# A change to a kernel

A Trainium2 kernel in raw Bass. Each change is traced through the code before it is run; then its result is given, and at the end why.

## The inputs

From the reference program:

~~~python
kernel_name = 'mk_conv_preact_d4_conv_nchw384_r2_411509'
~~~

The reference program's inputs, by name, type and shape:

~~~text
x: float32 [16, 192, 32, 32]
L0_conv_qkv_w: float32 [576, 192]
L0_conv_proj_w: float32 [192, 192]
L0_conv_proj_b: float32 [192]
L1_conv_x_proj_weight: float32 [4, 38, 192]
L1_conv_dt_projs_weight: float32 [4, 192, 6]
L1_conv_dt_projs_bias: float32 [4, 192]
L1_conv_A_logs: float32 [768, 16]
L1_conv_Ds: float32 [768]
L1_conv_ln_weight: float32 [192]
L1_conv_ln_bias: float32 [192]
L2_conv_weight: float32 [192, 1, 3, 3]
L2_conv_bias: float32 [192]
L3_conv_in_proj_w: float32 [844, 192]
L3_conv_conv_w: float32 [448, 1, 3, 3]
L3_conv_conv_b: float32 [448]
L3_conv_dt_bias: float32 [12]
L3_conv_A_log: float32 [12]
L3_conv_D: float32 [12]
L3_conv_norm_w: float32 [384]
L3_conv_norm_b: float32 [384]
L3_conv_out_proj_w: float32 [192, 384]
~~~

## The kernel

This version passes the check below. Parts that the changes do not touch are left out, as marked.

~~~python
from contextlib import ExitStack
import concourse.bass as bass
from concourse import mybir
F32 = mybir.dt.float32
BF16 = mybir.dt.bfloat16
ALU = mybir.AluOpType
ACT = mybir.ActivationFunctionType
AX = mybir.AxisListType
B, C, H, W = 16, 192, 32, 32
L = H * W
HALF = 512
CT = [128, C - 128]
HEADS, DH = 6, 32
K, N, R = 4, 16, 6
TOP = 30
NH, HP, NS = 12, 32, 32
DI = NH * HP
ZT = DI // 128
Q = 128
NCH = L // Q
# ... lines 21 to 27 left out
def consts():
# ... lines 29 to 35 left out
    sel_y = (np.arange(128)[:, None, None] // 8 + 16 * np.arange(2)[None, :, None]
# ... lines 37 to 57 left out
def build(nc, x, out, wqk, wv, wp, pb, xpw, dtw, dtb, alog, ds, lnw, lnb, cw, cb, wz, wx, wdt,
          mcw, mcb, dtb3, alog3, d3, nw, nb, wo, ident, group, ones, sel_y_, upper, head_blocks,
          sel_head, mask, n_batch=B):
    ctx = ExitStack()
# ... lines 62 to 67 stand in the diff
            sems.append(s)
            return s
# ... lines 70 to 74 left out
        sel_y = sb("sel_y", [128, 2, 32])
# ... lines 76 to 109 left out
        X = sb("X", [128, 2, L])
        XI = sb("XI", [128, 2, L])
# ... lines 112 to 116 left out
        arena = sb("arena", [128, WORDS])
        used = [0]
        def area(shape, dt=F32):
            n = 1
            for s in shape:
                n *= s
            words = n if dt == F32 else (n + 1) // 2
            v = arena[:, used[0]:used[0] + words]
            used[0] += words
            assert used[0] <= WORDS, used[0]
            if dt != F32:
                v = v.bitcast(dt)
            if len(shape) > 1:
                names = "abcd"[:len(shape)]
                v = v.rearrange(f"p ({' '.join(names)}) -> p {' '.join(names)}",
                                **{n_: s for n_, s in zip(names[1:], shape[1:])})
            return v
        ps = [ctx.enter_context(nc.psum_tensor(f"ps{i}", [128, L], F32)) for i in range(4)]
        dt_d = nc.dram_tensor("scan_dt", [n_batch + 1, K, C, L], F32).ap()
        du_d = nc.dram_tensor("scan_dtu", [n_batch + 1, K, C, L], F32).ap()
        bc_d = nc.dram_tensor("scan_bc", [n_batch + 1, 2, 2 * 2 * N, L], F32).ap()
        x1_d = nc.dram_tensor("after_attention", [n_batch + 1, C, L], F32).ap()
        xn_d = nc.dram_tensor("scan_source", [n_batch + 1, C, L], F32).ap()
# ... lines 140 to 149 left out
        used[0] = 0
        mask_f = area([128])
        selhead_f = area([DI])
        with nc.Block() as block:
# ... lines 154 to 169 left out
            for g in range(2):
                for i in range(2):
                    at = 2 * N * i
                    two(w_xp[:, :, g, at:at + N], xpw[:, 2 * g, 16 * i:16 * i + N])
                    two(w_xp[:, :, g, at + N:at + 2 * N], xpw[:, 2 * g + 1, 16 * i:16 * i + N])
                    at = 2 * 2 * N + R * i
# ... lines 176 to 207 left out
            def load(queue, part, done):
                for dst, src in part:
# ... lines 210 to 213 left out
                    queue.dma_start(dst, src).then_inc(done, 16)
            @block.sync
            def _(sp):
# ... lines 217 to 224 left out
            def _(pool):
# ... lines 226 to 228 left out
            def _(act):
# ... lines 230 to 237 left out
            def _(dve):
# ... lines 239 to 243 left out
                for e in range(2):
                    nc.vector.memset(v_one[64 * e + DH:64 * e + DH + 1, :], 1.0).then_inc(s_w, 1)
# ... lines 246 to 284 left out
        def norm_var(dve, u):
# ... lines 286 to 289 left out
            nc.vector.tensor_tensor(g_t[:, :, 1], g_t[:, :, 1], g_t[:, :, 2], ALU.add).then_inc(g_dve, 1)
# ... lines 291 to 297 left out
        def norm_writes(m, writes, x_in=X, rows_of=CT):
            for t, n in enumerate(rows_of):
                src, dst = (v.rearrange("p (h w) -> p h w", w=W) if len(v.shape) == 2 else v
                            for v in (x_in[0:n, t, :], writes(t, n)))
                rows = slice(H // 2 * m, H // 2 * (m + 1))
                nc.vector.tensor_scalar(dst[:, rows, :], src[:, rows, :], g_t[0:n, t, 0:1], g_t[0:n, t, 2:3],
                                        ALU.subtract, ALU.mult).then_inc(g_xn, 1)
# ... lines 305 to 312 left out
        def norm_pe(pe, u):
            pe.wait_ge(g_stat, u + 1)
            for t in range(2):
                for s, m in enumerate(CT):
                    mm = nc.tensor.matmul(ps[0][:, 8 * t:8 * t + 3], c_group[0:m, s, 128 * t:128 * t + 128],
                                          g_mv[0:m, s, :], start=(s == 0), stop=(s == 1))
            mm.then_inc(g_sum, 1)
        def norm_act(act, u):
# ... lines 321 to 335 stand in the diff
        QQ = area([3, L])
        KK = area([3, L])
        QR = QQ.bitcast(BF16).rearrange("p t (l f) -> p t l f", f=2)[:, :, :, 1]
        KR = KK.bitcast(BF16).rearrange("p t (l f) -> p t l f", f=2)[:, :, :, 1]
        V = area([NCH, HEADS, 64])
        MXH = area([HEADS * NCH, 2], BF16)
        MX = area([HEADS * NCH], BF16)
# ... lines 343 to 346 left out
        PAIRS = HEADS // 2
        used[0] = at_front
        XT = area([2, L])
        XD = area([2, L])
# ... lines 351 to 356 stand in the diff
        a_vc = sem("attn_v_copied")
        a_s = sem("attn_rough_scores_ready")
        a_m = sem("attn_half_row_max_ready")
        a_mx = sem("attn_row_max_ready")
        a_r = sem("attn_max_rows_ready")
        a_rc = sem("attn_max_rows_copied")
        a_one = sem("attn_ones_set")
        a_st = sem("attn_scores_ready")
        a_e = sem("attn_exp_ready")
# ... lines 366 to 382 left out
        m_wd = [sem(f"scan_dt_in_dram_{u}") for u in range(6)]
        m_wu = [sem(f"scan_dtu_in_dram_{u}") for u in range(6)]
# ... lines 385 to 395 stand in the diff
            for t, (at, pitch) in enumerate(UNITS):
                if 0 <= hs - at < 16 * pitch and (hs - at) % pitch == 0:
                    return t, (hs - at) // pitch
# ... lines 399 to 405 stand in the diff
            for t, (at, pitch) in enumerate(UNITS):
                for m in range(2):
                    if hs == at + 8 * pitch * (m + 1) + 1:
# ... lines 409 to 413 left out
        def front_sp(sp, image):
            for hs in range(HS):
                if hs == 0:
# ... lines 417 to 432 stand in the diff
                    s, v = u // 3, u % 3
                    if hs == DT_END[u] + 1:
                        sp.wait_ge(m_dt, u + 1)
                        if v < 2:
                            sp.dma_start(dt_d[image, s + 2 * v, 0:128, :], DT[:, u % 4, :]).then_inc(m_wd[u], 16)
# ... lines 438 to 441 left out
                    if hs == DT_END[u] + 2:
                        sp.wait_ge(m_du, u + 1)
                        if v < 2:
                            sp.dma_start(du_d[image, s + 2 * v, 0:128, :], DU[:, u % 3, :]).then_inc(m_wu[u], 16)
# ... lines 446 to 457 left out
        def front_pool(pool):
            for hs in range(HS):
                if hs == 0:
                    pool.memset(V[:, :, :, DH:64], 1.0).then_inc(a_one, 1)
                for u in range(6):
                    if hs == DT_END[u] + 1:
                        pool.wait_ge(m_dt, u + 1)
                        if u >= 3:
                            pool.wait_ge(m_t, 2)
                            pool.wait_ge(m_wu[u - 3], 16 if u < 5 else 32)
                        pool.tensor_tensor(DU[:, u % 3, :], DT[:, u % 4, :], source(u), ALU.mult).then_inc(m_du, 1)
                yield
        def front_pe(pe):
# ... lines 471 to 479 left out
            def values(v):
                if v < 3:
                    pe.wait_ge(a_qkc, 10 + v)
                else:
                    pe.wait_ge(a_vc, 1)
                for j in (2 * v, 2 * v + 1):
                    for c, m in enumerate(CT):
                        mm = nc.tensor.matmul(bank(v % 3)[:, 256 * (j % 2):256 * (j % 2) + C],
                                              XN[0:m, c, Q * j:Q * j + Q], w_v[0:m, c, :],
                                              start=(c == 0), stop=(c == 1))
                mm.then_inc(a_v, 1)
            def rough(t, r):
# ... lines 492 to 522 stand in the diff
                    r = slice(64 * e, 64 * e + DH + 1)
                    nc.tensor.matmul(bank(e), KK[r, t, Q * j:Q * j + Q], QQ[r, t, HALF * m:HALF * m + HALF],
                                     start=True, stop=True).then_inc(a_st, 1)
            def head_sums(t, k):
                j, u = k % 8, 16 * t + k
                pe.wait_ge(a_e, 2 * u + 2)
# ... lines 529 to 536 left out
            def project_out(m):
                pe.wait_ge(a_o, 10 + 2 * m)
                if m == 0:
                    pe.wait_ge(a_e, 96)
# ... lines 541 to 547 left out
            def lowered(s, h):
                if s == 0:
                    pe.wait_ge(g_xn, 4 + 2 * (h + 1))
                else:
                    pe.wait_ge(m_t, 2)
                for c, m in enumerate(CT):
                    mm = nc.tensor.matmul(bank(2 * s + h)[0:XDW, :], w_xp[0:m, c, s, :],
                                          (XN, XT)[s][0:m, c, HALF * h:HALF * h + HALF],
                                          start=(c == 0), stop=(c == 1))
                mm.then_inc(m_xd, 1)
            def steps_of(u):
# ... lines 559 to 562 left out
                for h in range(2):
                    mm = nc.tensor.matmul(bank(2 * (u % 2) + h), w_dt[RP:XDW, s, v, :],
                                          XD[RP:XDW, s, HALF * h:HALF * h + HALF], start=True, stop=True)
                mm.then_inc(m_dtp, 1)
            for hs in range(HS):
                if hs == 5:
                    norm_pe(pe, 0)
                if 10 <= hs < 22:
# ... lines 571 to 597 stand in the diff
                yield
        def front_act(act):
            for hs in range(HS):
                if hs == 7:
                    norm_act(act, 0)
                if 11 <= hs < 23:
# ... lines 604 to 606 left out
                    if k == 0:
                        nc.scalar.activation(QQ[:, t, HALF * h:HALF * h + HALF], bank(n % 3), ACT.Copy).then_inc(a_qkc, 1)
                    else:
                        nc.scalar.activation(KK[:, t, HALF * h:HALF * h + HALF], bank(n % 3), ACT.Identity,
                                             bias=v_one[:]).then_inc(a_qkc, 1)
                if 23 <= hs < 27:
                    v = hs - 23
                    act.wait_ge(a_v, v + 1)
# ... lines 615 to 628 stand in the diff
                    act.wait_ge(a_pv, 8 * w + 8)
                    if w > 0:
                        act.wait_ge(a_o, 2 * w)
                    nc.scalar.activation(OC[:, :], bank(2), ACT.Copy).then_inc(a_oc, 1)
                t, k = unit_at(hs)
                if t is not None:
                    u = 16 * t + k
                    if u >= 2:
                        act.wait_ge(a_pv, u - 1)
                    for e in range(2):
# ... lines 639 to 653 stand in the diff
                for u in range(6):
                    if hs == DT_AT[u] + 1:
# ... lines 656 to 669 left out
        def front_dve(dve):
            def add(m):
                cols = slice(HALF * m, HALF * m + HALF)
                for o in range(2):
                    dve.wait_ge(a_p, 2 * m + o + 1)
                    nc.vector.scalar_tensor_tensor(XI[:, o, cols], bank((3, 0, 1, 2)[2 * m + o]), v_pb[:, o:o + 1],
                                                   XI[:, o, cols], ALU.add, ALU.add).then_inc(a_x, 1)
            def normalised(t, n):
                return XN[0:n, t, :]
            for hs in range(HS):
                if hs == 4:
                    dve.wait_ge(s_x, 48)
                    norm_sums(dve, 0, XI)
                if hs == 6:
                    norm_var(dve, 0)
                if hs == 8:
# ... lines 686 to 708 stand in the diff
                        for e in range(2):
                            h, r = 2 * t + e, 64 * e
                            nc.vector.tensor_tensor(OA[DH * (h % 4):DH * (h % 4) + DH, h // 4, HALF * m:HALF * m + HALF],
                                                    OC[r:r + 32, :], RD[r + 32:r + 64, :], ALU.mult).then_inc(a_o, 1)
                if hs == 143:
                    add(0)
# ... lines 715 to 731 stand in the diff
                        if u >= 4:
# ... lines 733 to 736 left out
                    if hs == DT_END[u]:
# ... lines 738 to 741 left out
        m_bl = [sem(f"scan_b_block_loaded_{k}") for k in range(K)]
        m_cb = [sem(f"scan_c_block_loaded_{k}") for k in range(K)]
        m_dtl = [sem(f"scan_dt_block_loaded_{i}") for i in range(DTR)]
        m_dul = [sem(f"scan_dtu_block_loaded_{i}") for i in range(DUR)]
        m_ya = sem("scan_source_loaded")
        m_xr = sem("after_attention_loaded")
        m_da = sem("scan_decay")
# ... lines 749 to 751 left out
        m_hc = sem("scan_product")
        m_y = sem("scan_products_summed")
        m_ev = sem("scan_group_taken")
        m_mu = sem("scan_mean_ready")
        m_ce = sem("scan_centred")
        m_sq = sem("scan_squares_ready")
        m_va = sem("scan_var_ready")
        m_sd = sem("scan_std_ready")
        m_rs = sem("scan_rstd_ready")
# ... lines 761 to 766 stand in the diff
            for k in (s, s + 2):
                RUNS.append((len(STEPS), k))
                for r in range(2):
                    for q in range(4 if c == 0 else 2):
                        for f in range(2):
                            STEPS.append((g, k, 8 * c + 2 * q + r, q, r, f))
        NSTEP = len(STEPS)
        GROUP_END = [max(i for i, st in enumerate(STEPS) if st[0] == g) for g in range(4)]
# ... lines 775 to 780 left out
        def wait_inputs(eng, i):
            if inputs_by_pool(i):
                eng.wait_ge(m_bup, inputs_by_pool(i))
            if inputs_by_vector(i):
                eng.wait_ge(m_buv, inputs_by_vector(i))
        def wait_input(eng, i):
            if on_pool(i):
                eng.wait_ge(m_bup, inputs_by_pool(i))
# ... lines 789 to 815 stand in the diff
                    pe.wait_ge(ready, 4 if src is YA else 2 + each * h)
                    for c, m in enumerate(CT):
# ... lines 818 to 887 stand in the diff
                nc.scalar.activation(ps[2][:], dtr[:, i // 2 % DTR, :], ACT.Exp,
                                     scale=v_na[:, at:at + 1]).then_inc(m_da, 1)
            decay(0)
            for i in range(NSTEP):
                next(front)
                if i + 1 < NSTEP:
                    decay(i + 1)
                next(front)
            halves = [slice(HALF * h, HALF * h + HALF) for h in range(2)]
            for h in range(2):
                for c, m in enumerate(CT):
                    act.wait_ge(m_ce, 2 * h + c + 1)
                    nc.scalar.activation(SQR[0:m, c, halves[h]], YA[0:m, c, halves[h]], ACT.Square).then_inc(m_sq, 1)
            for h in range(2):
                act.wait_ge(m_va, h + 1)
                nc.scalar.activation(RSTD[:, halves[h]], ps[1][:, halves[h]], ACT.Ln, bias=v_eps5[:]).then_inc(m_sd, 1)
            for h in range(2):
                act.wait_ge(m_sd, h + 1)
                nc.scalar.activation(RSTD[:, halves[h]], RSTD[:, halves[h]], ACT.Exp, scale=-0.5).then_inc(m_rs, 1)
            for h in range(2):
                for c, m in enumerate(CT):
# ... lines 909 to 922 stand in the diff
                c = g % 2
                n = CT[c]
                if g < 2:
                    dve.wait_ge(m_ya, 32)
                    nc.vector.scalar_tensor_tensor(YA[0:n, c, :], YA[0:n, c, :], v_dsum[0:n, c:c + 1], ps[3][0:n, :],
                                                   ALU.mult, ALU.add).then_inc(m_ev, 1)
                else:
                    dve.wait_ge(m_ev, g - 1)
                    y = YA[0:n, c, :].rearrange("p (h w) -> p h w", w=W)
                    nc.vector.tensor_tensor(y, y, ps[3][0:n, :].rearrange("p (w h) -> p h w", h=H),
                                            ALU.add).then_inc(m_ev, 1)
            for i in range(NSTEP):
                _, k, _, _, _, _ = STEPS[i]
                next(front)
                wait_input(dve, i)
                dve.wait_ge(m_da, i + 1)
                o = slice(None, None, -1) if k >= 2 else slice(None)
                nc.vector.tensor_tensor_scan(step[:, i % NBUF, o], ps[2][:, o], step[:, i % NBUF, o], 0.0,
                                             ALU.mult, ALU.add).then_inc(m_h, 1)
# ... lines 942 to 961 left out
            for h in range(2):
                for c, m in enumerate(CT):
                    dve.wait_ge(m_ge, 2 * h + c + 1)
                    nc.vector.tensor_tensor(X[0:m, c, halves[h]], X[0:m, c, halves[h]], YA[0:m, c, halves[h]],
                                            ALU.add).then_inc(m_x, 1)
# ... lines 967 to 980 stand in the diff
                    state_input(i)
            for i in range(NSTEP):
                _, k, _, _, _, f = STEPS[i]
# ... lines 984 to 992 stand in the diff
        XP = area([2, PAD * PAD])
        CD = area([9, 128])
        S = [area([2, L]) for _ in range(2)]
        M8 = area([2, 5, 8])
        XPv = XP.rearrange("p t (h w) -> p t h w", w=PAD)
        k_z = sem("conv_border_cleared")
# ... lines 999 to 1017 left out
        def conv_pool(pool):
            pool.wait_ge(m_y, NSTEP // BATCH)
# ... lines 1020 to 1025 left out
        def conv_dve(dve):
            k = 0
            def step(ins):
# ... lines 1029 to 1039 left out
            for t, n in ((1, CT[1]), (0, CT[0])):
# ... lines 1041 to 1052 left out
                nc.vector.tensor_tensor(X[0:n, t, :], X[0:n, t, :], S[1][0:n, t, :], ALU.add).then_inc(k_x, 1)
        used[0] = 0
# ... lines 1055 to 1278 left out
        def mix_act(act):
# ... lines 1280 to 1324 left out
            def scale(h):
# ... lines 1326 to 1379 left out
        def mix_dve(dve):
# ... lines 1381 to 1401 left out
            for sign in range(2):
                for p in range(3):
                    at = 32 * p + NH * sign
# ... lines 1405 to 1418 left out
            for dst, own, ones_ in ((csi, NH, NH + 1), (csl, NH + 1, NH)):
                nc.vector.tensor_scalar(dst[0:STACK, :], csp[0:STACK, :], c_heads[:, own:own + 1],
                                        c_heads[:, ones_:ones_ + 1], ALU.mult, ALU.add).then_inc(b_st, 1)
# ... lines 1422 to 1439 left out
            def centre(h):
                y = Y[:, :, half(h)]
                dve.wait_ge(b_mu, h + 1)
                nc.vector.scalar_tensor_tensor(y, ps[1][:, HALF:L].unsqueeze(1).to_broadcast([128, ZT, HALF]),
                                               -C / DI, y, ALU.mult, ALU.add).then_inc(b_ce, 1)
# ... lines 1445 to 1457 left out
            def added(h):
                for o, n in enumerate(CT):
                    dve.wait_ge(b_o, 2 * h + o + 1)
                    xs = X[0:n, o, half(h)]
                    nc.vector.tensor_tensor(xs, xs, ps[0][0:n, half(o)], ALU.add).then_inc(b_x, 1)
            scaled_x(0)
            attention(0)
            for c in range(NCH):
# ... lines 1466 to 1479 left out
                nc.vector.tensor_tensor(Y[:, :, tokens(c)], ps[2][:, HALF:HALF + DI].rearrange("p (t q) -> p t q", q=Q),
                                        t1.rearrange("p (t q) -> p t q", q=Q), ALU.add).then_inc(b_yc, 1)
                dve.wait_ge(b_y, 3 * c + 3)
                dve.wait_ge(b_pd, c + 1)
                nc.vector.tensor_tensor(prev[0:32, (c + 1) % 2, :], ps[3][0:32, HALF:HALF + DI], st_t[0:32, :],
                                        ALU.add).then_inc(b_pr, 1)
                dve.wait_ge(b_yc, c + 1)
                for t in range(ZT):
                    y = Y[:, t, tokens(c)]
                    ins = nc.vector.scalar_tensor_tensor(y, XC[:, t, tokens(c)], v_d3[:, t:t + 1], y, ALU.mult, ALU.add)
# ... lines 1490 to 1500 left out
        def mix_pool(pool):
# ... lines 1502 to 1509 left out
            for c in range(NCH):
# ... lines 1511 to 1517 left out
                pool.tensor_tensor(XW[:, c % 2, :].rearrange("p (h q) -> p h q", q=HP),
                                   XDT[:, c % 2, :].rearrange("p (h q) -> p h q", q=HP),
# ... lines 1520 to 1528 stand in the diff
            def _(sp):
                sp.sem_inc(s_out, 1)
# ... lines 1531 to 1536 stand in the diff
                    pass
            @block.scalar
            def _(act):
                for _ in front_act(act):
                    pass
            @block.vector
            def _(dve):
# ... lines 1544 to 1546 left out
            def _(pool):
                for _ in front_pool(pool):
                    pass
        clear()
        with nc.Fori(0, n_batch) as b:
            with nc.Block() as block:
                @block.sync
# ... lines 1554 to 1559 stand in the diff
                @block.tensor
                def _(pe):
                    scan_pe(pe, front_pe(pe))
                    norm_pe(pe, 2)
                    conv_pe(pe)
                    norm_pe(pe, 3)
# ... lines 1566 to 1579 stand in the diff
                    dve.wait_ge(k_x, 2)
                    norm_dve(dve, 3, lambda t, n: XN[0:n, t, :])
# ... lines 1582 to 1588 stand in the diff
        with nc.Block() as block:
# ... lines 1590 to 1595 stand in the diff
    wqkv = f["L0_conv_qkv_w"].T
    def stacks(xp):
        o = np.zeros((C, K, 102), xp.dtype)
        for s in range(K):
            g, j = s // 2, s % 2
            for part in range(3):
                for i in range(2):
                    at = 32 * part + 16 * i
# ... lines 1604 to 1636 left out
~~~

## The check

Each version is built for the chip and then run in the instruction-level simulator with its race detector on. The run must end, and the outputs must be finite and agree with the reference within bounds. A version can fail by a data race, a semaphore race, a deadlock, NaN or inf, wrong values, a read of memory that it has not written, or a refusal by the build. The simulator fills memory that was never written with NaN and refuses most reads of bytes that still belong to an earlier tile. The race detector takes semaphore waits and drains, with what follows from them, as order. Queue order serves between TensorE's matmuls and transposes, except in the row-tile case below; on another engine it does not order a compute instruction's write after an earlier compute instruction's read, whatever the distance. It also counts as data races, when nothing orders them, two engines on one PSUM bank and 32-partition quadrant, reads included; two matmuls from different row tiles of one tiling mode into one bank and quadrant; and two Pool instructions in which different Q7 cores both read or both write the same 16 partitions, the cores being counted from each operand's start partition. A wait on an engine's compute instruction covers its earlier compute instructions. Most reads of SBUF or PSUM bytes last written under another tensor's name are refused, padding included.

## Change 1, to the kernel above

~~~diff
--- before.py
+++ after.py
@@ -62,6 +62,11 @@
     with ctx:
         def sb(name, shape, dt=F32):
             return ctx.enter_context(nc.sbuf_tensor(name, shape, dt))
+        s_out = ctx.enter_context(nc.semaphore("image_stored"))
+        p_b = ctx.enter_context(nc.semaphore("scan_first_b_blocks_loaded"))
+        p_c = ctx.enter_context(nc.semaphore("scan_first_c_blocks_loaded"))
+        p_dt = ctx.enter_context(nc.semaphore("scan_first_dt_loaded"))
+        p_du = ctx.enter_context(nc.semaphore("scan_first_dtu_loaded"))
         sems = []
         def sem(name):
             s = ctx.enter_context(nc.semaphore(name))
@@ -321,15 +326,11 @@
             act.wait_ge(g_var, 2 * u + 1)
             nc.scalar.activation(g_t[:, :, 3], g_t[:, :, 2], ACT.Sqrt, bias=v_eps5[:, :]).then_inc(g_std, 1)
         s_x = sem("image_loaded")
-        s_out = ctx.enter_context(nc.semaphore("image_stored"))
         used[0] = 0
         DTR, DUR, NBUF, LEAD, BATCH = 2, 3, 8, 2, 4
-        Bb = area([4, L])
-        Cb = area([4, L])
-        dtr = area([DTR, L])
-        dur = area([DUR, L])
         step = area([NBUF, L])
         YA = area([2, L])
+        late = area([4, L])
         SQR = step[:, 0:2, :]
         RSTD = step[:, 2, :]
         at_front = used[0]
@@ -351,6 +352,12 @@
         TT = area([3, L])
         DT = area([4, L])
         DU = area([3, L])
+        used[0] = at_front + 14480
+        early = area([4, L])
+        dtr = area([DTR, L])
+        dur = area([DUR, L])
+        Bb = [early[:, 0, :], early[:, 1, :], late[:, 0, :], late[:, 1, :]]
+        Cb = [early[:, 2, :], early[:, 3, :], late[:, 2, :], late[:, 3, :]]
         a_qk = sem("attn_qk_psum_ready")
         a_qkc = sem("attn_qk_copied")
         a_v = sem("attn_v_psum_ready")
@@ -385,11 +392,12 @@
         f_x = sem("front_image_in_dram")
         f_out = sem("front_all_in_dram")
         HS = 192
-        ROUGH = [16, 52, 88]
+        ROUGH = [16, 48, 80]
+        MAX_ROWS = [49, 85, 121]
         UNITS = [(52, 2), (88, 2), (124, 1)]
-        DT_AT = (161, 163, 165, 172, 174, 176)
-        LN_AT = (169, 180)
-        DT_END = (170, 171, 172, 181, 182, 183)
+        DT_AT = (163, 165, 167, 175, 177, 179)
+        LN_AT = (171, 183)
+        DT_END = (174, 175, 176, 186, 187, 188)
         def bank(i):
             return ps[i // 2][:, HALF * (i % 2):HALF * (i % 2) + HALF]
         def unit_at(hs):
@@ -399,7 +407,7 @@
             return None, 0
         def rough_at(hs):
             for t, at in enumerate(ROUGH):
-                if 0 <= hs - at < 36:
+                if 0 <= hs - at < 32:
                     return t, hs - at
             return None, 0
         def sums_at(hs):
@@ -417,16 +425,16 @@
                     for c, m in enumerate(CT):
                         sp.dma_start(XI[0:m, c, :], x[image, 128 * c:128 * c + m, :]).then_inc(s_x, 16)
                     sp.dma_start(XI[64:128, 1, :], x[image, 128:C, :]).then_inc(s_x, 16)
-                if hs == 150:
+                if hs == 151:
                     sp.wait_ge(a_x, 4)
                     for c, m in enumerate(CT):
                         sp.dma_start(x1_d[image, 128 * c:128 * c + m, :], XI[0:m, c, :]).then_inc(f_x, 16)
-                if hs == 156:
+                if hs == 157:
                     sp.wait_ge(g_xn, 8)
                     for c, m in enumerate(CT):
                         sp.dma_start(xn_d[image, 128 * c:128 * c + m, :], XN[0:m, c, :]).then_inc(f_x, 16)
                 for s in range(2):
-                    if hs == 160 + 2 * s:
+                    if hs == 160 + 3 * s:
                         sp.wait_ge(m_xc, 2 * s + 2)
                         sp.dma_start(bc_d[image, s, :, :], XD[0:RP, s, :]).then_inc(m_bw, 16)
                 for u in range(6):
@@ -492,31 +500,26 @@
                 h, j, m = 2 * t + r // 16, r // 2 % 8, r % 2
                 if r == 0:
                     pe.wait_ge(a_qkc, 4 * (t + 1))
-                    if t > 0:
-                        pe.wait_ge(a_rc, 4 * t)
-                else:
+                if t + r > 0:
                     pe.wait_ge(a_m, 32 * t + r)
                 at = 64 * (h % 2)
                 nc.tensor.matmul(bank(3), QR[at:at + DH, t, Q * j:Q * j + Q],
                                  KR[at:at + DH, t, HALF * m:HALF * m + HALF], start=True, stop=True).then_inc(a_s, 1)
-            def max_rows(t, m):
+            def max_rows(t):
                 pe.wait_ge(a_mx, t + 1)
-                if m == 1:
-                    pe.wait_ge(a_rc, 4 * t + 2)
+                pe.wait_ge(*((a_e, 32 * t) if t > 0 else (a_vc, 4)))
                 for e in range(2):
                     at = 64 * e + DH
-                    for j in range(4 * m, 4 * m + 4):
+                    for j in range(NCH):
                         i = NCH * (2 * t + e) + j
-                        mm = nc.tensor.matmul(bank(3)[at:at + 1, Q * (j % 4):Q * (j % 4) + Q], MX[:, i:i + 1],
+                        mm = nc.tensor.matmul(ps[0][at:at + 1, Q * j:Q * j + Q], MX[:, i:i + 1],
                                               c_identb[:], start=True, stop=True)
                 mm.then_inc(a_r, 1)
             def scores(t, k):
                 m, j = k // 8, k % 8
                 u = 16 * t + k
                 if k == 0:
-                    pe.wait_ge(a_rc, 4 * (t + 1))
-                if u == 0:
-                    pe.wait_ge(a_vc, 4)
+                    pe.wait_ge(a_rc, 2 * (t + 1))
                 else:
                     pe.wait_ge(a_e, 2 * u)
                 for e in range(2):
@@ -571,27 +574,28 @@
                     project(hs - 10)
                 if 22 <= hs < 26:
                     values(hs - 22)
+                t, r = rough_at(hs)
+                if t is not None:
+                    rough(t, r)
+                for t in range(PAIRS):
+                    if hs == MAX_ROWS[t]:
+                        max_rows(t)
                 t, k = unit_at(hs)
                 if t is not None:
                     scores(t, k)
                 for t, (at, pitch) in enumerate(UNITS):
                     if 0 <= hs - at - pitch < 16 * pitch and (hs - at) % pitch == 0:
                         head_sums(t, (hs - at) // pitch - 1)
-                t, r = rough_at(hs)
-                if t is not None and r < 32:
-                    rough(t, r)
-                if t is not None and r in (33, 34):
-                    max_rows(t, r - 33)
                 if hs == 142:
                     project_out(0)
-                if hs == 147:
+                if hs == 148:
                     project_out(1)
-                if hs == 150:
+                if hs == 151:
                     norm_pe(pe, 1)
-                if hs in (155, 156):
-                    lowered(0, hs - 155)
-                if hs in (158, 159):
-                    lowered(1, hs - 158)
+                if hs in (156, 157):
+                    lowered(0, hs - 156)
+                if hs in (159, 160):
+                    lowered(1, hs - 159)
                 for u in range(6):
                     if hs == DT_AT[u]:
                         steps_of(u)
@@ -615,14 +619,13 @@
                     nc.scalar.activation(V[:, 2 * v:2 * v + 2, :, 0:DH],
                                          bank(v % 3).rearrange("p (j c) -> p j c", j=2)[:, :, 0:C].rearrange(
                                              "p j (h d) -> p j h d", d=DH), ACT.Copy).then_inc(a_vc, 1)
-                t, r = rough_at(hs)
-                if t is not None and r in (34, 35):
-                    m = r - 34
-                    act.wait_ge(a_r, 2 * t + m + 1)
+                for t in range(PAIRS):
                     for e in range(2):
-                        at = 64 * e + DH
-                        nc.scalar.activation(QQ[at:at + 1, t, HALF * m:HALF * m + HALF], bank(3)[at:at + 1, :], ACT.Copy,
-                                             scale=-1.0).then_inc(a_rc, 1)
+                        if hs == MAX_ROWS[t] + 1 + e:
+                            act.wait_ge(a_r, t + 1)
+                            at = 64 * e + DH
+                            nc.scalar.activation(QQ[at:at + 1, t, :], ps[0][at:at + 1, :], ACT.Copy,
+                                                 scale=-1.0).then_inc(a_rc, 1)
                 t, m = sums_at(hs)
                 if t is not None:
                     w = 2 * t + m
@@ -639,15 +642,15 @@
                         act.wait_ge(a_st, 2 * u + e + 1)
                         nc.scalar.activation(PT[:, 2 * (u % 2) + e, :], bank(e), ACT.Exp,
                                              scale=DH ** -0.5).then_inc(a_e, 1)
-                if hs == 152:
+                if hs == 153:
                     norm_act(act, 1)
-                if hs in (155, 156):
-                    c = hs - 155
+                if hs in (156, 157):
+                    c = hs - 156
                     act.wait_ge(g_xn, 7 + c)
                     nc.scalar.activation(XT[:, c, :].rearrange("p (w h) -> p w h", h=H),
                                          XN[:, c, :].rearrange("p (h w) -> p w h", w=W), ACT.Copy).then_inc(m_t, 1)
-                if hs in (157, 158, 160, 161):
-                    s, h = (hs - 157) // 3, (hs - 157) % 3
+                if hs in (158, 159, 161, 162):
+                    s, h = (hs - 158) // 3, (hs - 158) % 3
                     act.wait_ge(m_xd, 2 * s + h + 1)
                     nc.scalar.activation(XD[0:XDW, s, HALF * h:HALF * h + HALF], bank(2 * s + h)[0:XDW, :],
                                          ACT.Copy).then_inc(m_xc, 1)
@@ -686,23 +689,23 @@
                     norm_rstd(dve, 0)
                 if hs in (8, 9):
                     norm_writes(hs - 8, normalised, XI)
-                t, r = rough_at(hs)
-                if t is not None and 1 <= r <= 32:
-                    i = 32 * t + r - 1
+                t, r = rough_at(hs - 1)
+                if t is not None:
+                    i = 32 * t + r
                     dve.wait_ge(a_s, i + 1)
                     nc.vector.reduce_max(MXH[:, i // 2, i % 2:i % 2 + 1], bank(3), AX.X).then_inc(a_m, 1)
-                    if r == 32:
+                    if r == 31:
                         dve.wait_ge(a_m, 32 * (t + 1))
                         two = slice(16 * t, 16 * t + 16)
                         nc.vector.tensor_tensor(MX[:, two], MXH[:, two, 0], MXH[:, two, 1], ALU.max).then_inc(a_mx, 1)
-                for k in (1, 3, 4):
+                for k in (2, 4, 5):
                     t, m = sums_at(hs - k)
                     if t is None:
                         continue
                     w = 2 * t + m
-                    if k < 4:
+                    if k < 5:
                         dve.wait_ge(a_oc, w + 1)
-                        cols = slice(HALF // 4 * (k - 1), HALF // 4 * (k + 1))
+                        cols = slice(HALF // 4 * (k - 2), HALF // 4 * k)
                         nc.vector.reciprocal(RD[:, cols], OC[:, cols]).then_inc(a_rd, 1)
                     else:
                         dve.wait_ge(a_rd, 2 * w + 2)
@@ -715,17 +718,17 @@
                 if hs == 144:
                     dve.wait_ge(a_x, 2)
                     norm_stats(0, XI)
-                if hs == 148:
+                if hs == 149:
                     add(1)
-                if hs == 149:
+                if hs == 150:
                     dve.wait_ge(a_x, 4)
                     norm_sums(dve, 1, XI, begun=True)
-                if hs == 151:
+                if hs == 152:
                     norm_var(dve, 1)
-                if hs == 153:
+                if hs == 154:
                     norm_rstd(dve, 1)
-                if hs in (153, 154):
-                    norm_writes(hs - 153, normalised, XI, (128, 128))
+                if hs in (154, 155):
+                    norm_writes(hs - 154, normalised, XI, (128, 128))
                 for u in range(6):
                     if hs == DT_AT[u] + 2:
                         dve.wait_ge(m_lin, u + 1)
@@ -761,6 +764,8 @@
         m_n = sem("scan_normalised")
         m_ge = sem("scan_gelu_ready")
         m_x = sem("scan_added")
+        def du_loads(m):
+            return sum(q % DUR == m % DUR for q in range(2, m + 1))
         STEPS = []
         RUNS = []
         for g, (s, c) in enumerate(((0, 0), (0, 1), (1, 0), (1, 1))):
@@ -789,27 +794,28 @@
             else:
                 eng.wait_ge(m_buv, inputs_by_vector(i))
         def scan_pe(pe, front):
-            def sums(n):
-                pe.wait_ge(m_hc, BATCH * (n + 1))
+            def sums(n, h):
+                if h == 0:
+                    pe.wait_ge(m_hc, BATCH * (n + 1))
                 g = STEPS[BATCH * n][0]
-                if g > 0 and BATCH * n == GROUP_END[g - 1] + 1:
+                if h == 0 and g > 0 and BATCH * n == GROUP_END[g - 1] + 1:
                     pe.wait_ge(m_ev, g)
-                seen = {st[3] for st in STEPS[GROUP_END[g - 1] + 1 if g else 0:BATCH * n]}
-                for h in range(2):
-                    fresh = set(seen)
-                    for i in range(BATCH * n, BATCH * n + BATCH):
-                        _, _, _, q, r, _ = STEPS[i]
-                        mm = nc.tensor.matmul(ps[3][32 * q:32 * q + 32, HALF * h:HALF * h + HALF], sel_y[:, r, :],
-                                              step[:, i % NBUF, HALF * h:HALF * h + HALF], start=q not in fresh,
-                                              stop=not any(st[0] == g and st[3] == q for st in STEPS[i + 1:]))
-                        fresh.add(q)
-                mm.then_inc(m_y, 1)
+                fresh = {st[3] for st in STEPS[GROUP_END[g - 1] + 1 if g else 0:BATCH * n]}
+                for i in range(BATCH * n, BATCH * n + BATCH):
+                    _, _, _, q, r, _ = STEPS[i]
+                    mm = nc.tensor.matmul(ps[3][32 * q:32 * q + 32, HALF * h:HALF * h + HALF], sel_y[:, r, :],
+                                          step[:, i % NBUF, HALF * h:HALF * h + HALF], start=q not in fresh,
+                                          stop=not any(st[0] == g and st[3] == q for st in STEPS[i + 1:]))
+                    fresh.add(q)
+                if h == 1:
+                    mm.then_inc(m_y, 1)
             for i in range(NSTEP):
                 next(front)
-                if i % BATCH == 1 and i > BATCH:
-                    sums(i // BATCH - 1)
                 next(front)
-            sums(NSTEP // BATCH - 1)
+                if i >= BATCH and i % BATCH < 2:
+                    sums(i // BATCH - 1, i % BATCH)
+            for h in range(2):
+                sums(NSTEP // BATCH - 1, h)
             pe.wait_ge(m_lin, 6)
             for src, ready, each, done, P in ((YA, m_ev, 0, m_mu, ps[0]), (SQR, m_sq, 2, m_va, ps[1])):
                 for h in range(2):
@@ -818,70 +824,70 @@
                         mm = nc.tensor.matmul(P[:, HALF * h:HALF * h + HALF], c_mean[0:m, :],
                                               src[0:m, c, HALF * h:HALF * h + HALF], start=(c == 0), stop=(c == 1))
                     mm.then_inc(done, 1)
+        def states(sp, image, k, done):
+            s = k % 2
+            for f in range(2):
+                at = 2 * N * (k // 2) + 8 * f
+                sp.dma_start(Bb[2 * (k // 2) + f], bc_d[image, s, at:at + 8, :].unsqueeze(0).to_broadcast(
+                    [16, 8, L])).then_inc(done, 16)
+        def outputs(sp, image, k, done):
+            s = k % 2
+            for f in range(2):
+                at = 2 * N * (k // 2) + N + 8 * f
+                sp.dma_start(Cb[2 * (k // 2) + f], bc_d[image, s, at:at + 8, :].unsqueeze(0).to_broadcast(
+                    [16, 8, L])).then_inc(done, 16)
+        def spread_dt(sp, image, i, done):
+            _, k, j, _, _, _ = STEPS[i]
+            sp.dma_start(dtr[:, i // 2 % DTR, :], dt_d[image, k, 16 * j:16 * j + 16, :].unsqueeze(1).to_broadcast(
+                [16, 8, L])).then_inc(done, 16)
+        def spread_du(sp, image, i, done):
+            _, k, j, _, _, _ = STEPS[i]
+            sp.dma_start(dur[:, i // 2 % DUR, :], du_d[image, k, 16 * j:16 * j + 16, :].unsqueeze(1).to_broadcast(
+                [16, 8, L])).then_inc(done, 16)
+        def ahead(sp, image):
+            states(sp, image, 0, p_b)
+            for i in (0, 2):
+                spread_du(sp, image, i, p_du)
+                spread_dt(sp, image, i, p_dt)
+            outputs(sp, image, 0, p_c)
         def scan_sp(sp, b, front):
-            def states(k):
-                s = k % 2
-                if s == 1:
-                    wait_inputs(sp, RUNS[2 + k // 2 + 1][0] - 1)
-                for f in range(2):
-                    at = 2 * N * (k // 2) + 8 * f
-                    sp.dma_start(Bb[:, 2 * (k // 2) + f, :], bc_d[b, s, at:at + 8, :].unsqueeze(0).to_broadcast(
-                        [16, 8, L])).then_inc(m_bl[k], 16)
-            def outputs(k):
-                s = k % 2
-                if s == 1:
-                    sp.wait_ge(m_hc, RUNS[2 + k // 2 + 1][0])
-                for f in range(2):
-                    at = 2 * N * (k // 2) + N + 8 * f
-                    sp.dma_start(Cb[:, 2 * (k // 2) + f, :], bc_d[b, s, at:at + 8, :].unsqueeze(0).to_broadcast(
-                        [16, 8, L])).then_inc(m_cb[k], 16)
-            def spread_dt(i):
-                _, k, j, _, _, _ = STEPS[i]
-                m = i // 2
-                if m >= DTR:
-                    sp.wait_ge(m_da, i - 2 * DTR + 2)
-                sp.dma_start(dtr[:, m % DTR, :], dt_d[b, k, 16 * j:16 * j + 16, :].unsqueeze(1).to_broadcast(
-                    [16, 8, L])).then_inc(m_dtl[m % DTR], 16)
-            def spread_du(i):
-                _, k, j, _, _, _ = STEPS[i]
-                m = i // 2
-                if m >= DUR:
-                    wait_inputs(sp, i - 2 * DUR + 1)
-                sp.dma_start(dur[:, m % DUR, :], du_d[b, k, 16 * j:16 * j + 16, :].unsqueeze(1).to_broadcast(
-                    [16, 8, L])).then_inc(m_dul[m % DUR], 16)
-            states(0)
-            spread_du(0)
-            spread_dt(0)
-            outputs(0)
-            spread_du(2)
-            spread_dt(2)
-            spread_du(4)
-            states(2)
-            outputs(2)
-            for c, m in enumerate(CT):
-                sp.dma_start(YA[0:m, c, :], xn_d[b, 128 * c:128 * c + m, :]).then_inc(m_ya, 16)
             for i in range(NSTEP):
                 next(front)
+                if i == 0:
+                    spread_du(sp, b, 4, m_dul[2])
+                    states(sp, b, 2, m_bl[2])
+                    outputs(sp, b, 2, m_cb[2])
+                    for c, m in enumerate(CT):
+                        sp.dma_start(YA[0:m, c, :], xn_d[b, 128 * c:128 * c + m, :]).then_inc(m_ya, 16)
+                for k, at in ((1, 40), (3, 48)):
+                    if i == at:
+                        last = RUNS[2 + k // 2 + 1][0] - 1
+                        wait_inputs(sp, last)
+                        states(sp, b, k, m_bl[k])
+                        sp.wait_ge(m_hc, last + 1)
+                        outputs(sp, b, k, m_cb[k])
                 if i % 2 == 0:
-                    if i == 40:
-                        states(1)
-                        outputs(1)
-                    if i == 48:
-                        states(3)
-                        outputs(3)
                     if i + 2 * DUR < NSTEP:
-                        spread_du(i + 2 * DUR)
+                        wait_inputs(sp, i + 1)
+                        spread_du(sp, b, i + 2 * DUR, m_dul[i // 2 % DUR])
                     if i + 2 * DTR < NSTEP:
-                        spread_dt(i + 2 * DTR)
+                        sp.wait_ge(m_da, i + 2)
+                        spread_dt(sp, b, i + 2 * DTR, m_dtl[i // 2 % DTR])
                 if i == 4:
                     sp.wait_ge(s_out, 32 * b + 1)
                     for c, m in enumerate(CT):
                         sp.dma_start(X[0:m, c, :], x1_d[b, 128 * c:128 * c + m, :]).then_inc(m_xr, 16)
                 next(front)
-        def scan_act(act, front):
+            wait_inputs(sp, NSTEP - 1)
+            sp.wait_ge(m_da, NSTEP)
+            sp.wait_ge(m_hc, NSTEP)
+        def scan_act(act, b, front):
             def decay(i):
                 _, k, j, _, _, f = STEPS[i]
-                act.wait_ge(m_dtl[i // 2 % DTR], 16 * (i // 2 // DTR + 1))
+                if i == 0:
+                    act.wait_ge(p_dt, 32 * b + 32)
+                if i // 2 >= DTR:
+                    act.wait_ge(m_dtl[i // 2 % DTR], 16 * (i // 2 // DTR))
                 if i:
                     act.wait_ge(m_h, i)
                 at = 24 * k + 2 * j + f
@@ -909,14 +915,19 @@
                     act.wait_ge(m_n, 2 * h + c + 1)
                     nc.scalar.activation(YA[0:m, c, halves[h]], YA[0:m, c, halves[h]], ACT.Gelu, bias=v_lnb[0:m, c:c + 1],
                                          scale=v_lnw[0:m, c:c + 1]).then_inc(m_ge, 1)
-        def scan_dve(dve, front):
+        def scan_dve(dve, b, front):
             def state_input(i):
                 _, k, _, _, _, f = STEPS[i]
                 if i >= NBUF:
                     dve.wait_ge(m_y, (i - NBUF) // BATCH + 1)
-                dve.wait_ge(m_dul[i // 2 % DUR], 16 * (i // 2 // DUR + 1))
-                dve.wait_ge(m_bl[k], 32)
-                nc.vector.tensor_tensor(step[:, i % NBUF, :], dur[:, i // 2 % DUR, :], Bb[:, 2 * (k // 2) + f, :],
+                if i == 1:
+                    dve.wait_ge(p_du, 32 * b + 32)
+                    dve.wait_ge(p_b, 32 * b + 32)
+                if i // 2 >= 2:
+                    dve.wait_ge(m_dul[i // 2 % DUR], 16 * du_loads(i // 2))
+                if k:
+                    dve.wait_ge(m_bl[k], 32)
+                nc.vector.tensor_tensor(step[:, i % NBUF, :], dur[:, i // 2 % DUR, :], Bb[2 * (k // 2) + f],
                                         ALU.mult).then_inc(m_buv, 1)
             def taken(g):
                 dve.wait_ge(m_y, GROUP_END[g] // BATCH + 1)
@@ -967,14 +978,19 @@
                 if h == 0:
                     dve.wait_ge(m_x, 2)
                     norm_stats(0)
-        def scan_pool(pool, front):
+        def scan_pool(pool, b, front):
             def state_input(i):
                 _, k, _, _, _, f = STEPS[i]
                 if i >= NBUF:
                     pool.wait_ge(m_y, (i - NBUF) // BATCH + 1)
-                pool.wait_ge(m_dul[i // 2 % DUR], 16 * (i // 2 // DUR + 1))
-                pool.wait_ge(m_bl[k], 32)
-                pool.tensor_tensor(step[:, i % NBUF, :], dur[:, i // 2 % DUR, :], Bb[:, 2 * (k // 2) + f, :],
+                if i == 0:
+                    pool.wait_ge(p_du, 32 * b + 32)
+                    pool.wait_ge(p_b, 32 * b + 32)
+                if i // 2 >= 2:
+                    pool.wait_ge(m_dul[i // 2 % DUR], 16 * du_loads(i // 2))
+                if k:
+                    pool.wait_ge(m_bl[k], 32)
+                pool.tensor_tensor(step[:, i % NBUF, :], dur[:, i // 2 % DUR, :], Bb[2 * (k // 2) + f],
                                    ALU.mult).then_inc(m_bup, 1)
             for i in range(LEAD):
                 if on_pool(i):
@@ -984,9 +1000,12 @@
                 next(front)
                 if i + LEAD < NSTEP and on_pool(i + LEAD):
                     state_input(i + LEAD)
-                pool.wait_ge(m_cb[k], 32)
+                if k:
+                    pool.wait_ge(m_cb[k], 32)
+                elif i == 0:
+                    pool.wait_ge(p_c, 32 * b + 32)
                 pool.wait_ge(m_h, i + 1)
-                pool.tensor_tensor(step[:, i % NBUF, :], step[:, i % NBUF, :], Cb[:, 2 * (k // 2) + f, :],
+                pool.tensor_tensor(step[:, i % NBUF, :], step[:, i % NBUF, :], Cb[2 * (k // 2) + f],
                                    ALU.mult).then_inc(m_hc, 1)
                 next(front)
         used[0] = 0
@@ -1520,9 +1539,9 @@
                                    dte[:, NH * c:NH * c + NH].unsqueeze(2).to_broadcast([128, NH, HP]),
                                    ALU.mult).then_inc(b_xw, 1)
         def clear():
-            engines = (nc.sync, nc.tensor, nc.vector, nc.scalar, nc.gpsimd)
-            for i, s in enumerate(sems):
-                engines[i % len(engines)].sem_clear(s)
+            numbers = sorted(s.num for s in sems)
+            assert numbers == list(range(numbers[0], numbers[0] + len(numbers)))
+            nc.sync.sem_clear(range(numbers[0], numbers[-1] + 1))
             nc.all_engine_barrier()
         with nc.Block() as block:
             @block.sync
@@ -1531,6 +1550,7 @@
                 for _ in front_sp(sp, 0):
                     pass
                 front_stored(sp)
+                ahead(sp, 0)
             @block.tensor
             def _(pe):
                 for _ in front_pe(pe):
@@ -1554,6 +1574,7 @@
                 def _(sp):
                     scan_sp(sp, b, front_sp(sp, b + 1))
                     front_stored(sp)
+                    ahead(sp, b + 1)
                     sp.wait_ge(b_x, 4)
                     for c, m in enumerate(CT):
                         sp.dma_start(out[b, 128 * c:128 * c + m, :], X[0:m, c, :]).then_inc(s_out, 16)
@@ -1566,14 +1587,14 @@
                     mix_pe(pe)
                 @block.scalar
                 def _(act):
-                    scan_act(act, front_act(act))
+                    scan_act(act, b, front_act(act))
                     norm_act(act, 2)
                     conv_act(act)
                     norm_act(act, 3)
                     mix_act(act)
                 @block.vector
                 def _(dve):
-                    scan_dve(dve, front_dve(dve))
+                    scan_dve(dve, b, front_dve(dve))
                     dve.wait_ge(m_x, 4)
                     norm_dve(dve, 2, lambda t, n: XPv[0:n, t, 1:1 + H, 1:1 + W], begun=True, room=k_z)
                     conv_dve(dve)
@@ -1582,7 +1603,7 @@
                     mix_dve(dve)
                 @block.gpsimd
                 def _(pool):
-                    scan_pool(pool, front_pool(pool))
+                    scan_pool(pool, b, front_pool(pool))
                     conv_pool(pool)
                     mix_pool(pool)
             clear()
@@ -1590,6 +1611,8 @@
             @block.sync
             def _(sp):
                 sp.wait_ge(s_out, 32 * n_batch + 1)
+                for s in (p_b, p_du, p_dt, p_c):
+                    sp.wait_ge(s, 32 * n_batch + 32)
 def layout(inp):
     import numpy as np
     f = {k: np.ascontiguousarray(v) for k, v in inp.items()}
~~~

### Trace

**Step 1, the diff in order.**
- `s_out` moves ahead of `sems`; `p_b`, `p_c`, `p_dt`, `p_du` are new and outside `sems`.
- Arena: `Bb`, `Cb`, `dtr`, `dur` leave the front. `step` and `YA` now start it, followed by `late`. `early`, `dtr`, `dur` sit at `at_front + 14480`.
- `ROUGH`, `MAX_ROWS`, `DT_AT`, `LN_AT`, `DT_END` and other slots are retimed.
- `max_rows` writes `ps[0]` in one go; ACT copies two full rows, so `a_rc` counts 2 per pair.
- `sums` is split into halves, at i%4 = 0 and 1.
- `ahead` loads the next image's first blocks at the end of SP's front; the scan waits on `p_*`.
- `clear` becomes one ranged clear on SP.

**Step 2, semaphore counts.** `ahead` issues two DMAs on each `p_*`, so each gains 32 per image. The waits are `32 * b + 32`, and the last Block waits for `32 * n_batch + 32`. Only a full total meets a wait, and these semaphores are never cleared. `dur`: m=2 is loaded on `m_dul[2]` and `du_loads(2)`=1; m=3 has slot 0 and count 1; m=5 has slot 2 and count 2 (q=2,5). `dtr`: m=2 waits 16 on `m_dtl[0]`, loaded at i=0. All agree. The `on_pool` lines are left out; `i == 0` on Pool and `i == 1` on Vector fit only if the two engines take those steps in that way.

**Step 3, are the buffers free when `ahead` writes?** `scan_sp` ends with `wait_inputs(sp, NSTEP - 1)`, `m_da` ≥ 96 and `m_hc` ≥ 96. These cover the reads of `dur`/`Bb`, `dtr` and `Cb`. The DRAM sources follow `front_stored(sp)`, whose body is left out. Image index `n_batch` exists, since the DRAM tensors have `n_batch + 1` entries.

**Step 4, max rows.** Pair 0: rough runs hs 16–47, its last max falls at hs 48, and `max_rows(0)` comes at 49. It overwrites banks 0 and 1. `values` used banks 0,1,2,0, and `a_vc` ≥ 4 covers ACT's reads of them and its earlier copies. Pair 1 at 85 waits `a_e` ≥ 32, which is all of pair 0's exps (units 52–82). Pair 2 at 121 waits 64; its units end at 118. ACT copies at +1 and +2, and `scores` with k=0 waits `a_rc` ≥ 2(t+1) before banks 0/1 are written again. Rough stays on bank 3, and r=0 of t=1 waits `a_m` ≥ 32. Closed by those waits.

**Step 5, tail of the front.** OA for the last w falls at 141+5=146, and `project_out(1)` at 148 waits `a_o` ≥ 12. `add(1)` 149, `norm_sums` 150, `norm_pe` 151, `norm_var` 152, ACT 153, rstd 154 keep producer before consumer. For the XD copies, hs 158,159,161,162 give (s,h) = (0,0),(0,1),(1,0),(1,1). The last stores are at 188+2=190 < 192.

**Step 6, split sums.** n=0 runs at i=4 (h=0) and i=5 (h=1), with `m_y` on the second. `state_input(8)` is issued at i=6 and needs `m_y` ≥ 1. The front hs pieces ahead of it on PE need only DVE work of the same hs. For group ends, n=7 now finishes after hs 67, where it used to fall between 66 and 67. Where DVE calls `taken(0)` is left out, so that order stays open but shows no fault.

**Step 7, the moved arena, in words.** New: `step` 0–8191, `YA` 8192–10239, `late` 10240–14335, so `at_front` = 14336. Visible front 2 is 2048+2048+3072+4096+3072 = 14336, under 14480. `early` starts at 28816, and the block ends at 28816+4096+2048+3072 = 38032. The old front base was 23552, and 23552+14480 is also 38032, so the end has not grown if the front fills 14480. Mix extents are left out.

Old: `Bb` 0–4095, `Cb` 4096–8191, `dtr` from 8192, `dur` from 10240, `step` from 13312. So words 0–8191 held blocks that are dead once the scan's products are done. Now they hold `step`, and `SQR = step[:, 0:2, :]` is 0–2047 while `RSTD = step[:, 2, :]` is 2048–3071.

**Step 8, who else starts at word 0?** The conv part, unchanged: `used[0] = 0`, `XP = area([2, PAD * PAD])`, then `CD = area([9, 128])`, then `S`. So XP's first border row begins at word 0, inside SQR. The question is whether any conv write is issued while SQR or RSTD is live.

`conv_pool` opens with `pool.wait_ge(m_y, NSTEP // BATCH)`, which is 24. That is met when the last `sums` half is done. It proves that the `Bb`, `Cb` and `step` products have been read. Its body is left out, but it is Pool's only conv routine, and `k_z` is "conv_border_cleared", passed as `room=k_z` to the norm that fills XP. If Pool does that clearing, it follows this wait.

After the same `m_y` = 24, the layer norm only begins: DVE does `taken(3)`, PE makes means, DVE centres, and ACT runs `nc.scalar.activation(SQR[0:m, c, halves[h]], ..., ACT.Square)` behind `m_ce`. PE then reads SQR for the variance behind `m_sq`, and ACT writes RSTD with Ln and Exp.

No printed wait on Pool mentions `m_ce`, `m_sq`, `m_va`, `m_rs` or `m_n`, and ACT's Square waits on nothing from Pool. Both follow `m_y` ≥ 24 and neither follows the other. A zero of XP's border row 0 (word 0 on) and a Square write to SQR t=0 (words 0–511 for h=0) touch the same bytes unordered. The overview page of the Trainium skill says that engines run in parallel and order only through semaphores.

In the old layout conv reached XP + CD + 2·2048 + M8, about 7.6k words with a 34-wide pad, below `step` at 13312, so that wait was enough. The move removed that margin.

**Step 9, remaining places.** The ranged clear asserts contiguous numbers; moving `s_out` out of the middle serves that. The DVE XP interior comes after `m_x` ≥ 4, so it is past the RSTD readers; only the early conv writes are exposed.

**Step 10, weighing.** The PSUM changes and the `p_*` counts hold. The fault met first is Pool's early clearing of XP at word 0 against ACT's Square writes and PE's reads of SQR. The detector should report it in the first loop trip, whatever the timing, since no order exists. Wrong values could follow on some schedules, but the race ranks above them. The remaining doubt is a wait hidden in the few omitted `conv_pool` lines; nothing printed supplies one. A data race is expected.

Verdict before the run: it fails with a data race (chance of passing: 10 in 100).

### Result

The version failed with a data race.

~~~text
RaceCondition: Single-core race (core 0)
WRITE(arena) without proper synchronization with prior op WRITE(arena) which is Pool instruction #233, but this WRITE is only synchronized with Pool instructions through #232.
Prior Instruction I-6277 :  PL Memset wait:S[front_all_in_dram]>=1 out=[dt.float32@arena_set:[[38400, 128], [1, 2312]]] mode=Const constant=0  update:S[conv_border_cleared]++1
Current Instruction I-4428 : ACT Activation wait:S[scan_centred]>=1 out=[dt.float32@arena_set:[[38400, 128], [1, 512]]] in=[dt.float32@arena_set+8192:[[38400, 128], [1, 512]], 0, 1, 0] func=ActivationFunctionType.Square  update:S[scan_squares_ready]++1
~~~

## Trying a fix

Step 8 found it: Pool's Memset #233, `[1, 2312]` at arena word 0, is unordered with ACT's Square I-4428, which knows Pool only through #232. `SQR` and `RSTD` need dead words beyond conv's; `late` supplies them without a new wait and keeps the moved arena.

~~~diff
--- before.py
+++ after.py
@@ -332,6 +332,6 @@
         YA = area([2, L])
         late = area([4, L])
-        SQR = step[:, 0:2, :]
-        RSTD = step[:, 2, :]
+        SQR = late[:, 0:2, :]
+        RSTD = late[:, 2, :]
         at_front = used[0]
         QQ = area([3, L])
~~~

`SQR` and `RSTD` now take words 10240 to 13311, past conv's roughly 7640. Square follows `m_ce`, hence `m_y` at 24 and `m_hc` at 96, so every read of `late` is over. No count and no space total changes. The remaining risk is a second fault hidden so far: the omitted mix areas may reach the blocks that `ahead` fills from word 28816, or an omitted line may touch `late` early. Chance of passing: 77 in 100.

The patched version passed the check.

The run confirms that the two moved lines satisfy the check; the patched version was not run on a chip. This is a cure: the shared bytes are gone, and no wait was added. It gives up no overlap and no part of the change. The two lines were not tested apart, but `RSTD` at 2048–3071 also met the cleared words 2048–2311. The worry about omitted mix areas was a guess, and the check found no fault there.

## Why change 1 failed

The rule is the check's: two engines that touch the same bytes, at least one of them writing, need an order between them that semaphore waits or drains give. A shared predecessor is not enough: the border clearing and the Squares both come after `m_y` reaches 24, and neither waits for the other.

Before the change `step` began at word 13312, while conv ends at 2312 + 1152 + 4096 + 80 = 7640, so distance protected these lines. A chip could be harmed too: the overview page of the Trainium skill calls unsynchronized access to the same memory a real hazard, and squares could be zeroed or left in the border (not run).

The trace in hindsight. Step 8 decided it, and step 7 supplied its word ranges: 14336, 28816, 38032 and about 7.6k (7640) recount correctly. Step 4's "its units end at 118" belongs to pair 1, whose exps the wait for 64 covers; pair 2's units run at 124–139.

Step 8 rested on left-out lines for "If Pool does that clearing". The message settles this: a Pool Memset does it, over 2312 words rather than only a border row. Step 6's "need only DVE work of the same hs" is too narrow: PE's `norm_pe` at hs 5 follows DVE's `norm_sums` at hs 4. The slip did not bear on the verdict. The open `taken(0)` order in step 6 also rested on unprinted lines. That the patched version passes shows no check failure there.

To carry over. When a shared arena is re-packed, recompute the word ranges of every phase that shares it, and check that what orders a phase's first write to any word also puts it after the last use of whatever lay there, aliases such as `SQR` and `RSTD` included.
